# A change to a kernel

A Trainium2 kernel in Tile for eight cores. Each change is traced through the code before it is run; then its result is given, and at the end why.

## The inputs

From the reference program:

~~~python
kernel_name = 'mk_audio_tower_d1_tok_audfeat512_r4_aff45f'
~~~

The reference program's inputs, by name, type and shape, before any split over the cores:

~~~text
x: bfloat16 [32, 256, 64]
L0_tok_W: bfloat16 [128, 320]
L0_tok_b: bfloat16 [128]
L0_tok_gamma: bfloat16 [128]
L0_tok_beta: bfloat16 [128]
L0_attn_qkv_w: bfloat16 [128, 384]
L0_attn_qkv_b: bfloat16 [384]
L0_attn_rpb: bfloat16 [16, 25]
L0_attn_proj_w: bfloat16 [128, 128]
L0_attn_proj_b: bfloat16 [128]
L0_ffn_Wg: bfloat16 [128, 8]
L0_ffn_bg: bfloat16 [8]
L0_ffn_W1: bfloat16 [8, 128, 512]
L0_ffn_b1: bfloat16 [8, 512]
L0_ffn_W2: bfloat16 [8, 512, 128]
L0_ffn_b2: bfloat16 [8, 128]
~~~

## The kernel

This version passes the check below. Lines that stand in the diff are not repeated here, as marked.

~~~python
from concourse import bass, mybir
from concourse.libnrt import PhysicalAddress, get_dma_mask_from_physical, logical_to_physical_core_id
A = mybir.AluOpType
F = mybir.ActivationFunctionType
# ... lines 5 to 11 stand in the diff
    return {"x": (("core_a", "core_b", "hbm"), None, None)}
def ov(ap, off, dims):
    return bass.AP(ap.tensor, ap.offset + off, [list(ap.ap[0])] + [list(d) for d in dims])
def slot_of(gi):
    return 4 * (gi // 4) + SLOT_OF[gi % 4]
def row(ap):
    return ap.rearrange("(o c) -> o c", o=1)
def kernel(tc, ins, outs):
    nc = tc.nc
    v, s, g, pe = nc.vector, nc.scalar, nc.gpsimd, nc.tensor
    out = outs[0]
    x = ins["x"]
    with tc.sbuf_pool(name="sb", bufs=1) as sb, tc.psum_pool(name="ps", bufs=1) as ps:
        def T(shape, dt=BF, name=None, bufs=1):
            return sb.tile(shape, dt, name=name, tag=name, bufs=bufs)
        def P(name, dt=F32):
            return ps.tile([128, 512] if dt == F32 else [128, 1024], dt, name=name, tag="mm", bufs=4)
        def P2(name):
            return ps.tile([128, 2, 512], F32, name=name, tag="big", bufs=2)
        with tc.manual_schedule():
            xs = T([128, 576], name="xs")
            xall = x[:, :, :].rearrange("b t d -> (b t d)")
            base = bass.AP(xall.tensor, xall.offset, [[512, 127], [1, 576]])
            nc.sync.dma_start(out=xs[0:127, :], in_=base)
            wn = T([128, 320], name="wn")
            nc.scalar.dma_start(out=wn[:], in_=ins["L0_tok_W"][:, :])
            nc.scalar.dma_start(out=xs[127:128, 0:512], in_=row(xall[127 * 512 : 128 * 512]))
            nc.gpsimd.dma_start(out=xs[127:128, 512:576], in_=row(xall[0:64]))
            s.preload_act_table_set("natural_log_exp_and_others")
            prow = T([8, 128], name="prow")
            nc.sync.dma_start(out=prow[0:1, :], in_=row(ins["L0_tok_b"][:]))
            nc.sync.dma_start(out=prow[1:2, :], in_=row(ins["L0_tok_gamma"][:]))
            nc.sync.dma_start(out=prow[2:3, :], in_=row(ins["L0_tok_beta"][:]))
            nc.sync.dma_start(out=prow[3:6, :], in_=ins["L0_attn_qkv_b"][:].rearrange("(a c) -> a c", a=3))
            nc.sync.dma_start(out=prow[6:7, :], in_=row(ins["L0_attn_proj_b"][:]))
            qkvw = T([128, 384], name="qkvw")
            nc.sync.dma_start(out=qkvw[:], in_=ins["L0_attn_qkv_w"][:, :])
            pw = T([128, 128], name="pw")
            nc.sync.dma_start(out=pw[:], in_=ins["L0_attn_proj_w"][:, :])
            wg = T([128, 8], name="wg")
            nc.sync.dma_start(out=wg[:], in_=ins["L0_ffn_Wg"][:, :])
            bg = T([128, 8], name="bg")
# ... lines 54 to 59 stand in the diff
            g.memset(idf[:], 0.0)
            g.affine_select(out=idf[:], in_=idf[:], pattern=[[-1, 128]], compare_op=A.not_equal, fill=1.0, base=0, channel_multiplier=1)
            rp = T([128, 25], name="rp")
            rsrc = ins["L0_attn_rpb"][:, :]
            g.dma_start(out=rp[:], in_=bass.AP(rsrc.tensor, rsrc.offset, [[0, 8], [25, 16], [1, 25]]))
            eps = T([128, 1], F32, name="eps")
# ... lines 66 to 71 stand in the diff
            v.tensor_copy(idb[:], idf[:])
            nidb = T([128, 128], name="nidb")
            v.tensor_scalar(nidb[:], idf[:], -1.0, None, A.mult)
            cen = T([128, 128], F32, name="cen")
            v.tensor_scalar(cen[:], idf[:], -1.0 / 128, None, A.add)
            ncen = T([128, 128], F32, name="ncen")
            v.tensor_scalar(ncen[:], cen[:], -1.0, None, A.mult)
            sel = T([16, 2], F32, name="sel")
            v.tensor_reduce(sel[:], ov(idf[0:16, 0:16], 0, [[1, 2], [2, 8]]), X.X, A.add)
            v.tensor_scalar(sel[:], sel[:], 0.125, None, A.mult)
            hs = T([128, 2, 32], name="hs")
            g.memset(hs[:], 1.0)
# ... lines 84 to 92 stand in the diff
            g.tensor_copy(rb[:, 0:13, :], ov(rp[:], 6, [[1, 13], [0, 63]]))
            for lo in (0, 64):
                for l in range(6):
                    g.tensor_copy(rb[lo : lo + 16, 0:13, l], rp[lo : lo + 16, 12 - l : 25 - l])
            for lo in (32, 96):
                for l in range(57, 63):
                    g.tensor_copy(rb[lo : lo + 16, 0:13, l], rp[lo : lo + 16, 62 - l : 75 - l])
            wp = ps.tile([128, 512], F32, name="wp", tag="big", bufs=2)
            for _ in range(6):
                pe.matmul(wp[:], warm[:, 0:128], warm[:], start=True, stop=True)
            tw = P("tw", BF)
            for k in range(3):
                n = 128 if k < 2 else 64
                pe.transpose(tw[0:n, 128 * k : 128 * k + 128], wn[:, 128 * k : 128 * k + n], idb[:])
            wT = T([128, 3, 128], name="wT")
            cols = T([128, 8], F32, name="cols")
            x2 = [T([128, 512], name=f"x2{h}") for h in range(2)]
            txs = []
            for h in range(2):
                tx8 = P(f"tx8{h}", BF)
                for j in range(8):
                    pe.transpose(tx8[:, 64 * j : 64 * j + 64], xs[64 * h : 64 * h + 64, 64 * j : 64 * j + 128], idb[64 * h : 64 * h + 64, 64 * h : 64 * h + 64])
                txs.append(tx8[:, 0:512].rearrange("p (a c) -> p c a", a=8))
            pt = P("pt", BF)
            pe.transpose(pt[:, 0:7], prow[0:7, :], idb[0:7, 0:7])
            for _ in range(2):
                pe.matmul(wp[:], warm[:, 0:128], warm[:], start=True, stop=True)
            v.tensor_copy(wT[:, 0:2, :], tw[:, 0:256].rearrange("p (a c) -> p a c", a=2))
            v.tensor_copy(wT[0:64, 2, :], tw[0:64, 256:384])
            v.tensor_copy(x2[0][:].rearrange("p (c a) -> p c a", a=8), txs[0])
            s.copy(x2[1][:].rearrange("p (c a) -> p c a", a=8), txs[1])
            v.tensor_copy(cols[:, 0:7], pt[:, 0:7])
            bst = T([128, 4, 6], F32, name="bst")
            for b in range(4):
                cp = P("cp")
                for k in range(3):
                    n = 128 if k < 2 else 64
                    o = 256 * (b % 2) + 2 * k
                    pe.matmul(cp[:, 0:252], wT[0:n, k, :], x2[b // 2][0:n, o : o + 252], start=(k == 0), stop=(k == 2))
                yo = 252 * (b % 2)
                s.activation(yf[:, b // 2, yo : yo + 252], cp[:, 0:252], F.Relu, bias=cols[:, 0:1])
                v.bn_stats(bst[:, b, :], yf[:, b // 2, yo : yo + 252])
            for h in range(2):
                g.tensor_copy(yb[:, h, 0:504], yf[:, h, 0:504])
            Ss = {}
            def bias(hf):
                S = Ss[hf] = P2("S")
                for a in range(2):
                    pe.matmul(S[:, a, 0:441], idb[:], rb[:, 7 * a : 7 * a + 7, :].rearrange("p j l -> p (j l)"), start=True, stop=False, skip_group_check=True)
            bias(0)
            bias(1)
            sm = T([128, 2], F32, name="sm")
            hs4 = T([128, 2, 4, 32], name="hs4")
            g.tensor_copy(hs4[:], ov(hs[:], 0, [[32, 2], [0, 4], [1, 32]]))
            wgf = T([128, 8], F32, name="wgf")
            g.tensor_copy(wgf[:], wg[:])
            dg = T([128, 136], F32, name="dg")
            g.tensor_copy(dg[:, 0:128], idf[:])
            pwg = T([128, 136], name="pwg")
            g.tensor_copy(pwg[:, 0:128], pw[:])
            bqs = T([128, 1], F32, name="bqs")
            sc = 8.0 ** -0.5
            g.tensor_scalar(bqs[:], cols[:, 3:4], sc, None, A.mult)
            v.bn_aggr(sm[:], bst[:])
            v.scalar_tensor_tensor(sm[:, 1:2], sm[:, 0:1], sm[:, 0:1], sm[:, 1:2], A.mult, A.add)
            tps = P("tps")
            pe.transpose(tps[0:2, 0:128], sm[:], idf[:])
            mine = T([2, 128], F32, name="mine")
            v.tensor_copy(mine[:], tps[0:2, 0:128])
            every = T([16, 128], F32, name="every")
            with tc.collective(replica_groups=GROUPS, shared_outs=[every[:]], sems=1) as cc:
                inc = cc.remote_dma_broadcast_einops(every[:], mine[:], remote_sem=cc.sems[0], repeat="R p c -> S (R p) c")
                cc.wait_inc(cc.sems[0], inc, acquire=[every[:]])
            w1 = T([128, 8, 512], name="w1")
            g.dma_start(out=w1[:], in_=ins["L0_ffn_W1"][:, :, :].rearrange("e h i -> h e i"))
            w2 = T([128, 8, 4, 128], name="w2")
            g.dma_start(out=w2[:], in_=ins["L0_ffn_W2"][:, :, :].rearrange("e (i c) h -> i e c h", c=4))
            es = T([128, 2, 128], name="es")
            te = P("te", BF)
            for par in range(2):
                pe.transpose(te[:, 128 * par : 128 * par + 128], hs4[:, par, :, :].rearrange("p r c -> p (r c)"), idb[:])
# ... lines 174 to 184 stand in the diff
            gp2 = P("gp2")
            pe.matmul(gp2[:, 0:8], pwTf[:], dg[:, 128:136], start=True, stop=True)
            s.copy(pwg[:, 128:136], gp2[:, 0:8])
            stp = P("stp")
            pe.matmul(stp[:, 0:2], every[:], sel[:], start=True, stop=True)
            st = T([128, 2], F32, name="st")
            v.tensor_copy(st[:], stp[:, 0:2])
            nv = T([128, 1], F32, name="nv")
            v.scalar_tensor_tensor(nv[:], st[:, 0:1], st[:, 0:1], st[:, 1:2], A.mult, A.subtract)
            s.activation(nv[:], nv[:], F.Ln, scale=-1.0, bias=eps[:])
            s.activation(nv[:], nv[:], F.Exp, scale=-0.5)
            acen = T([128, 128], name="acen")
            v.tensor_scalar(acen[:], cen[:], nv[:], cols[:, 1:2], A.mult, A.mult)
            ca = T([128, 1], F32, name="ca")
            v.tensor_tensor(ca[:], nv[:], cols[:, 1:2], A.mult)
            ncc = T([128, 1], F32, name="ncc")
            v.scalar_tensor_tensor(ncc[:], ca[:], st[:, 0:1], cols[:, 2:3], A.mult, A.subtract)
            ccen = T([128, 1], F32, name="ccen")
            dga = T([128, 136], F32, name="dga")
            cpbb = T([128, 128], F32, name="cpbb")
            cbt = T([128, 136], F32, name="cbt")
            npc = T([128, 1], F32, name="npc")
# ... lines 207 to 212 stand in the diff
                v.tensor_copy(ccen[:], ccp[:, 0:1])
            def token_const():
                cbp = P("cbp")
                pe.matmul(cbp[:, 0:136], cpbb[:], dg[:], start=True, stop=True)
                v.tensor_copy(cbt[:], cbp[:, 0:136])
            qkvs, prs, ps_, pns, pxs, h1s, xts, cbs = {}, {}, {}, {}, {}, {}, {}, {}
            xns, hps, rstds, qks, mxs = {}, {}, {}, {}, {}
            for h in range(2):
                qkvs[h] = T([128, 3, 504], name=f"qkv{h}")
                xns[h] = T([128, 504], name=f"xn{h}")
                prs[h] = T([128, 13, 504], name=f"pr{h}")
                pxs[h] = T([128, 13, 504], name=f"px{h}")
            def ln_h(hf, b):
                o = 252 * b
                hp = hps[hf, b] = P("hp")
                pe.matmul(hp[:, 0:252], acen[:], yb[:, hf, o : o + 252], start=True, stop=True)
            def ln_a(hf, b):
                hp = hps[hf, b]
                sq = T([128, 252], name="sq", bufs=2)
                s.activation(sq[:], hp[:, 0:252], F.Square, bias=ccen[:])
                pe.matmul(hp[:, 256:508], mo[:], sq[:], start=True, stop=True, skip_group_check=True)
            def ln_b(hf, b):
                hp = hps[hf, b]
                rstd = rstds[hf, b] = T([128, 252], F32, name="rstd", bufs=2)
                s.activation(rstd[:], hp[:, 256:508], F.Ln, bias=eps[:])
                s.activation(rstd[:], rstd[:], F.Exp, scale=-0.5)
            def ln_c(hf, b):
                o = 252 * b
                xn = xns[hf]
                v.scalar_tensor_tensor(xn[:, o : o + 252], hps[hf, b][:, 0:252], ccen[:], rstds[hf, b][:], A.add, A.mult)
                for i in range(2):
                    qk = qks[hf, b, i] = P("qk")
                    pe.matmul(qk[:, 0:252], qkvw[:, 128 * i : 128 * i + 128], xn[:, o : o + 252], start=True, stop=True)
                s.activation(qkvs[hf][:, 0, o : o + 252], qks[hf, b, 0][:, 0:252], F.Identity, bias=bqs[:], scale=sc)
            def ln_d(hf, b):
                o = 252 * b
                v.tensor_scalar(qkvs[hf][:, 1, o : o + 252], qks[hf, b, 1][:, 0:252], cols[:, 4:5], None, A.add)
            def val(hf):
                vv = P("vv")
                pe.matmul(vv[:, 0:504], qkvw[:, 256:384], xns[hf][:], start=True, stop=True)
                s.activation(qkvs[hf][:, 2, :], vv[:, 0:504], F.Identity, bias=cols[:, 5:6])
            def product(hf, b, a):
                pr, q0, k0, o = prs[hf], qkvs[hf][:, 0, :], qkvs[hf][:, 1, :], 252 * b
                nj, j0 = 7 - a, 7 * a
                g.tensor_tensor(ov(pr[:], 504 * j0 + o, [[504, nj], [246, 2], [1, 6]]), ov(q0, o, [[0, nj], [246, 2], [1, 6]]), ov(k0, o + j0, [[1, nj], [239, 2], [0, 6]]), A.mult)
                v.tensor_tensor(ov(pr[:], 504 * j0 + o + 6, [[504, nj], [1, 240]]), ov(q0, o + 6, [[0, nj], [1, 240]]), ov(k0, o + j0, [[1, nj], [1, 240]]), A.mult)
            def score(hf, b, a):
                S, pr, nj = Ss[hf], prs[hf], 7 - a
                for gi in (0, 2, 1, 3):
                    gi = gi + 4 * b
                    slot = slot_of(gi)
                    pb = 32 * (slot // 2)
                    pe.matmul(S[pb : pb + 32, a, 0 : 63 * nj].rearrange("p (j l) -> p j l", j=nj), hs[:, slot % 2, :], pr[:, 7 * a : 7 * a + nj, 63 * gi : 63 * gi + 63], start=False, stop=False, skip_group_check=True)
            def soft_a(hf):
                S = Ss[hf]
                mx = T([128, 63], name="mx", bufs=2)
                v.tensor_reduce(mx[:], S[:, :, 0:441].rearrange("p a (j l) -> p l a j", j=7), X.XY, A.max)
                mxs[hf] = mx
            def soft_m(hf):
                S, mx = Ss[hf], mxs[hf]
                for a in range(2):
                    pe.matmul(S[:, a, 0:441].rearrange("p (j l) -> p j l", j=7), nidb[:], ov(mx[:], 0, [[0, 7], [1, 63]]), start=False, stop=True, skip_group_check=True)
            def soft_e(hf):
                p_ = ps_[hf] = T([128, 2, 441], name="p_", bufs=2)
                s.activation(p_[:], Ss[hf][:, :, 0:441], F.Exp)
            def soft_s(hf):
                pf = ps_[hf][:].rearrange("p a c -> p (a c)")
                smp = P("smp")
                for j in range(13):
                    pe.matmul(smp[:, 0:63], idb[:], pf[:, 63 * j : 63 * j + 63], start=(j == 0), stop=(j == 12))
                ps_[hf, 1] = smp
            def soft_c(hf):
                pf = ps_[hf][:].rearrange("p a c -> p (a c)")
                rs = T([128, 63], name="rs", bufs=2)
                with nc.allow_low_precision("softmax weights are bf16"):
                    v.reciprocal(rs[:], ps_[hf, 1][:, 0:63])
                pn = pns[hf] = T([128, 13, 63], name="pn", bufs=2)
                v.tensor_tensor(pn[:], pf[:, 0:819].rearrange("p (j l) -> p j l", j=13), ov(rs[:], 0, [[0, 13], [1, 63]]), A.mult)
            def expand(hf, a, part):
                pn, px, nj = pns[hf], pxs[hf], 7 - a
                for slot in ORDER[4 * part : 4 * part + 4]:
                    gi = [k for k in range(8) if slot_of(k) == slot][0]
                    pb = 32 * (slot // 2)
                    ex = P("ex")
                    pe.matmul(ex[:, 0 : 63 * nj], es[pb : pb + 32, slot % 2, :], pn[pb : pb + 32, 7 * a : 7 * a + nj, :].rearrange("p j l -> p (j l)"), start=True, stop=True, tile_position=(pb, 0))
                    s.copy(px[:, 7 * a : 7 * a + nj, 63 * gi : 63 * gi + 63], ex[:, 0 : 63 * nj].rearrange("p (j l) -> p j l", j=nj))
            def weigh(hf, a, bs=(0, 1)):
# ... lines 300 to 309 stand in the diff
                for blk in range(4):
                    pe.matmul(tk[0:126, blk, 0:136], yf[:, hf, blk : blk + 501 : 4], dga[:], start=(blk % 2 == 0), stop=False, skip_group_check=True)
            def project(hf, a, blks):
# ... lines 313 to 319 stand in the diff
                st2 = T([126, 4, 6], F32, name=f"st2{hf}")
                mv2 = T([126, 4, 2], F32, name=f"mv2{hf}")
                for blk in range(4):
                    v.tensor_tensor(h1[:, blk, :], tk[0:126, blk, 0:136], cbt[0:126, :], A.add)
                for blk in range(4):
                    v.bn_stats(st2[:, blk, :], h1[:, blk, 0:128])
                for blk in range(4):
                    v.bn_aggr(mv2[:, blk, :], st2[:, blk, :])
                rs2 = T([126, 4], F32, name=f"rs2{hf}")
# ... lines 329 to 401 stand in the diff
                    lg0 = (arm.logical - rank) % 128
                    def phys(lg):
                        return logical_to_physical_core_id(lg, arm.node_id_4, trn_type="TRN2")
                    me, root = phys(lg0 + rank), phys(lg0)
                    assert me == arm.pa.phys
                    pa = PhysicalAddress.from_phys(root)
                    cc.remote_dma(
                        gath[hf][:, rank, :].bitcast(BF),
                        og[hf][:].rearrange("p a c -> p (a c)"),
                        remote_sem=cc.sems[hf],
                        pid=pa.pnc,
                        routing_id=pa.rid,
                        dma_engine_mask=get_dma_mask_from_physical(me, root),
                    )
                    if rank == 0:
                        total = sum(bin(get_dma_mask_from_physical(phys(lg0 + r), root)).count("1") for r in range(8))
                        cc.wait_inc(cc.sems[hf], total, acquire=[gath[hf][:]])
            def store(hf):
                of = out[:, :, :].rearrange("b t c -> (b t c)").rearrange("(r h p f) -> h p r f", r=8, h=2, p=126)
                gv = gath[hf][:].bitcast(BF)
                nc.sync.dma_start(out=of[hf, :, 0:4, :], in_=gv[:, 0:4, :])
                nc.sync.dma_start(out=of[hf, :, 4:8, :], in_=gv[:, 4:8, :])
            ln_h(0, 0)
            ln_h(0, 1)
            centre()
            ln_a(0, 0)
            ln_a(0, 1)
            ln_b(0, 0)
            ln_b(0, 1)
            ln_c(0, 0)
            ln_c(0, 1)
            ln_d(0, 0)
            product(0, 0, 0)
            product(0, 0, 1)
            ln_d(0, 1)
            val(0)
            ln_h(1, 0)
            ln_h(1, 1)
            ln_a(1, 0)
            ln_a(1, 1)
            ln_b(1, 0)
            ln_b(1, 1)
            score(0, 0, 0)
            score(0, 0, 1)
            product(0, 1, 0)
            score(0, 1, 0)
            product(0, 1, 1)
            score(0, 1, 1)
            soft_a(0)
            soft_m(0)
            soft_e(0)
            ln_c(1, 0)
            ln_c(1, 1)
            ln_d(1, 0)
            ln_d(1, 1)
            soft_s(0)
            product(1, 0, 0)
            soft_c(0)
            expand(0, 0, 0)
            val(1)
            product(1, 0, 1)
            product(1, 1, 0)
            expand(0, 0, 1)
            score(1, 0, 0)
            score(1, 0, 1)
            weigh(0, 0, (0,))
            product(1, 1, 1)
            expand(0, 1, 0)
            score(1, 1, 0)
            score(1, 1, 1)
            token_const()
            weigh(0, 0, (1,))
            soft_a(1)
            expand(0, 1, 1)
            soft_m(1)
            soft_e(1)
            residual(0)
            weigh(0, 1, (0,))
            soft_s(1)
            project(0, 0, (0, 1))
            soft_c(1)
            weigh(0, 1, (1,))
            expand(1, 0, 0)
            project(0, 0, (2, 3))
            project(0, 1, (0, 1))
            expand(1, 0, 1)
            project(0, 1, (2, 3))
# ... lines 489 to 524 stand in the diff
~~~

## The check

Each version is built for the chip and then run in the instruction-level simulator with its race detector on. The run must end, and the outputs must be finite and agree with the reference within bounds. A version can fail by a data race, a semaphore race, a deadlock, NaN or inf, wrong values, a read of memory that it has not written, or a refusal by the build. The simulator fills memory that was never written with NaN and refuses most reads of bytes that still belong to an earlier tile. Tile gives a tile its slot at its first write; tiles of one tag take their slots in the order in which the code first writes them, while other ready work may be reordered; a deadlock over slots is found when the kernel is built. The race detector takes semaphore waits and drains, with what follows from them, as order. Queue order serves between TensorE's matmuls and transposes, except in the row-tile case below; on another engine it does not order a compute instruction's write after an earlier compute instruction's read, whatever the distance. It also counts as data races, when nothing orders them, two engines on one PSUM bank and 32-partition quadrant, reads included; two matmuls from different row tiles of one tiling mode into one bank and quadrant; and two Pool instructions in which different Q7 cores both read or both write the same 16 partitions, the cores being counted from each operand's start partition. A wait on an engine's compute instruction covers its earlier compute instructions. Most reads of SBUF or PSUM bytes last written under another tensor's name are refused, padding included.

## Change 1, to the kernel above

~~~diff
--- before.py
+++ after.py
@@ -5,7 +5,13 @@
 X = mybir.AxisListType
 BF = mybir.dt.bfloat16
 F32 = mybir.dt.float32
+F16 = mybir.dt.float16
+I32 = mybir.dt.int32
+U16 = mybir.dt.uint16
+CAP = 224
+NSLOT = 8 * CAP
 GROUPS = [list(range(8))]
+ENGINES = [mybir.EngineType.PE, mybir.EngineType.Activation, mybir.EngineType.DVE]
 SLOT_OF = [0, 1, 3, 2]
 ORDER = (0, 2, 1, 3, 4, 6, 5, 7)
 def input_shard_spec():
@@ -54,6 +60,8 @@
             nc.sync.dma_start(out=bg[:], in_=row(ins["L0_ffn_bg"][:]).to_broadcast([128, 8]))
             b1n = T([8, 512], name="b1n")
             nc.sync.dma_start(out=b1n[:], in_=ins["L0_ffn_b1"][:, :])
+            b1r = T([1, 8, 512], name="b1r")
+            nc.sync.dma_start(out=b1r[:], in_=ins["L0_ffn_b1"][:, :].rearrange("(o e) i -> o e i", o=1))
             b2 = T([8, 128], name="b2")
             nc.sync.dma_start(out=b2[:], in_=ins["L0_ffn_b2"][:, :])
             idf = T([128, 128], F32, name="idf")
@@ -66,6 +74,8 @@
             v.memset(eps[:], 1e-5)
             warm = T([128, 512], name="warm")
             v.memset(warm[:], 0.0)
+            onesw = T([1, 256], name="onesw")
+            v.memset(onesw[:], 1.0)
             mo = T([128, 128], name="mo")
             v.memset(mo[:], 1.0 / 128)
             idb = T([128, 128], name="idb")
@@ -84,9 +94,38 @@
             for par in range(2):
                 g.affine_select(out=hs[:, par, :], in_=hs[:, par, :], pattern=[[-8, 32]], compare_op=A.is_ge, fill=0.0, base=128 * par, channel_multiplier=1)
                 g.affine_select(out=hs[:, par, :], in_=hs[:, par, :], pattern=[[8, 32]], compare_op=A.is_ge, fill=0.0, base=7 - 128 * par, channel_multiplier=-1)
+            ltb = T([126, 126], name="ltb")
+            onesb = T([126, 126], name="onesb")
+            tok = T([126, 8], F16, name="tok")
+            iot = T([126, 128], F16, name="iot")
+            expc = T([126, 8], F32, name="expc")
+            half = T([126, 64], F16, name="half")
+            repl = T([126, 8, 16], F16, name="repl")
+            idh = T([126, 126], F16, name="idh")
+            par_i = T([126, 1], I32, name="par_i")
+            par_f = T([126, 1], F32, name="par_f")
+            mks = [T([126, 2, 5, 8], name=f"mk{h}") for h in range(2)]
+            idxs = [T([128, NSLOT // 16 + 1], U16, name=f"idx{h}") for h in range(2)]
+            def dispatch_constants():
+                g.tensor_copy(idh[:], idf[0:126, 0:126])
+                g.memset(onesb[:], 1.0)
+                g.affine_select(out=ltb[:], in_=onesb[:], pattern=[[1, 126]], compare_op=A.is_gt, fill=0.0, base=0, channel_multiplier=-1)
+                g.iota(tok[:], [[0, 2], [126, 4]], base=0, channel_multiplier=1, allow_small_or_imprecise_dtypes=True)
+                g.iota(iot[:], [[1, 128]], base=0, channel_multiplier=0, allow_small_or_imprecise_dtypes=True)
+                g.iota(expc[:], [[CAP, 8]], base=0, channel_multiplier=0, allow_small_or_imprecise_dtypes=True)
+                g.memset(half[:], 1.0)
+                g.affine_select(out=half[:], in_=half[:], pattern=[[-2, 64]], compare_op=A.is_ge, fill=0.0, base=0, channel_multiplier=1)
+                g.affine_select(out=half[:], in_=half[:], pattern=[[2, 64]], compare_op=A.is_ge, fill=0.0, base=1, channel_multiplier=-1)
+                g.iota(par_i[:], [[0, 1]], base=0, channel_multiplier=1)
+                g.iota(repl[:], [[-1, 8], [1, 16]], base=0, channel_multiplier=0, allow_small_or_imprecise_dtypes=True)
+                for h in range(2):
+                    g.memset(mks[h][:, :, 4, :], 0.0)
+                    g.memset(idxs[h][:, NSLOT // 16 :], 0.0)
+                v.tensor_scalar(par_i[:], par_i[:], 1, 3, A.bitwise_and, A.logical_shift_left)
+                v.tensor_copy(par_f[:], par_i[:])
+                v.tensor_scalar(repl[:], repl[:], par_f[:], None, A.is_equal)
             yf = T([128, 2, 512], F32, name="yf")
             yb = T([128, 2, 512], name="yb")
-            pv = [T([128, 13, 512], name=f"pv{h}") for h in range(2)]
             gath = [T([126, 8, 256], F32, name=f"gath{h}") for h in range(2)]
             rb = T([128, 14, 63], name="rb")
             g.memset(rb[:, 13, :], -30000.0)
@@ -174,11 +213,14 @@
             pe.transpose(te[:, 256:384], pw[:], idb[:])
             for c in range(4):
                 pe.transpose(te[:, 512 + 8 * c : 520 + 8 * c], b1n[:].rearrange("e (i c) -> e c i", c=4)[:, c, :], idb[0:8, 0:8])
+            pe.transpose(te[:, 544:552], b2[:], idb[0:8, 0:8])
+            b2t = T([128, 8], F32, name="b2t")
             b1 = T([128, 4, 8], F32, name="b1")
             pwTf = T([128, 128], F32, name="pwTf")
             s.copy(pwTf[:], te[:, 256:384])
             s.copy(es[:], te[:, 0:256].rearrange("p (a c) -> p a c", a=2))
             s.copy(b1[:].rearrange("p c e -> p (c e)"), te[:, 512:544])
+            s.copy(b2t[:], te[:, 544:552])
             gp = P("gp")
             pe.matmul(gp[:, 0:8], cen[:], wgf[:], start=True, stop=True)
             s.copy(dg[:, 128:136], gp[:, 0:8])
@@ -207,6 +249,7 @@
             g.tensor_tensor(npc[:], cols[:, 6:7], ncc[:], A.subtract)
             g.tensor_copy(cpbb[:], npc[:].to_broadcast([128, 128]))
             g.tensor_scalar(dga[:], dg[:], ca[:], None, A.mult)
+            dispatch_constants()
             def centre():
                 ccp = P("ccp")
                 pe.matmul(ccp[:, 0:1], ncen[:], ncc[:], start=True, stop=True)
@@ -300,10 +343,9 @@
                 px, v0, nj, j0 = pxs[hf], qkvs[hf][:, 2, :], 7 - a, 7 * a
                 for b in bs:
                     o = 252 * b
-                    g.tensor_tensor(ov(pv[hf][:], 512 * j0 + o, [[512, nj], [246, 2], [1, 6]]), ov(px[:], 504 * j0 + o, [[504, nj], [246, 2], [1, 6]]), ov(v0, o + j0, [[1, nj], [239, 2], [0, 6]]), A.mult)
-                    v.tensor_tensor(ov(pv[hf][:], 512 * j0 + o + 6, [[512, nj], [1, 240]]), ov(px[:], 504 * j0 + o + 6, [[504, nj], [1, 240]]), ov(v0, o + j0, [[1, nj], [1, 240]]), A.mult)
+                    g.tensor_tensor(ov(px[:], 504 * j0 + o, [[504, nj], [246, 2], [1, 6]]), ov(px[:], 504 * j0 + o, [[504, nj], [246, 2], [1, 6]]), ov(v0, o + j0, [[1, nj], [239, 2], [0, 6]]), A.mult)
+                    v.tensor_tensor(ov(px[:], 504 * j0 + o + 6, [[504, nj], [1, 240]]), ov(px[:], 504 * j0 + o + 6, [[504, nj], [1, 240]]), ov(v0, o + j0, [[1, nj], [1, 240]]), A.mult)
             tks, lns = {}, {}
-            accs = [T([126, 4, 128], F32, name=f"acc{h}") for h in range(2)]
             def residual(hf):
                 tk4 = tks[hf] = P2("tk")
                 tk = tk4[:].rearrange("p a (b c) -> p (a b) c", b=2)
@@ -313,7 +355,7 @@
                 tk = tks[hf][:].rearrange("p a (b c) -> p (a b) c", b=2)
                 for blk in blks:
                     for j in range(7 * a, 13 if a else 7):
-                        pe.matmul(tk[0:126, blk, 0:136], pv[hf][:, j, blk : blk + 501 : 4], pwg[:], start=False, stop=(j == 12), skip_group_check=True)
+                        pe.matmul(tk[0:126, blk, 0:136], pxs[hf][:, j, blk : blk + 501 : 4], pwg[:], start=False, stop=(j == 12), skip_group_check=True)
             def norm2_a(hf):
                 tk = tks[hf][:].rearrange("p a (b c) -> p (a b) c", b=2)
                 h1 = h1s[hf] = T([126, 4, 136], F32, name=f"h1{hf}")
@@ -329,73 +371,172 @@
                 s.activation(rs2[:], mv2[:, :, 1], F.Ln, bias=eps[0:126, :])
                 s.activation(rs2[:], rs2[:], F.Exp, scale=-0.5)
                 lns[hf] = (mv2, rs2)
-            def norm2_b(hf):
+            lgs, mxs2, sls, flags, x2ns, wts, idx2s, hts, gt = {}, {}, {}, {}, {}, {}, {}, {}, {}
+            xgs, yts = {}, {}
+            for h in range(2):
+                xgs[h] = T([128, NSLOT + 16], name=f"xg{h}")
+                yts[h] = T([128, NSLOT], name=f"yt{h}")
+                idx2s[h] = T([128, 63], U16, name=f"idy{h}")
+                xts[h] = T([128, 504], name=f"xt{h}")
+            def select(hf):
+                h1, mk = h1s[hf], mks[hf]
+                rs2 = lns[hf][1]
+                lg = lgs[hf] = T([126, 4, 8], F32, name=f"lg{hf}")
+                v.tensor_tensor(lg[:], h1[:, :, 128:136], ov(rs2[:], 0, [[1, 4], [0, 8]]), A.mult)
+                v.tensor_tensor(lg[:], lg[:], ov(bg[0:126, :], 0, [[0, 4], [1, 8]]), A.add)
+                m12 = mxs2[hf] = T([126, 2, 4], F32, name=f"m12{hf}")
+                v.tensor_reduce(m12[:, 0, :], lg[:], X.X, A.max)
+                v.tensor_tensor(mk[:, 0, 0:4, :], lg[:], ov(m12[:], 0, [[1, 4], [0, 8]]), A.is_ge)
+                l2 = T([126, 4, 8], F32, name=f"l2{hf}")
+                v.scalar_tensor_tensor(l2[:], mk[:, 0, 0:4, :], -1e30, lg[:], A.mult, A.add)
+                v.tensor_reduce(m12[:, 1, :], l2[:], X.X, A.max)
+                v.tensor_tensor(mk[:, 1, 0:4, :], lg[:], ov(m12[:], 4, [[1, 4], [0, 8]]), A.is_ge)
+                rk = sls[hf] = P("rk")
+                sel_ = mk[:, 1, :, :].rearrange("p a e -> p (a e)")
+                pe.matmul(rk[0:126, 0:40], ltb[:], sel_, start=True, stop=False, skip_group_check=True)
+                for d in range(1, 5):
+                    pe.matmul(rk[0:126, 8 * d : 40], onesb[:], sel_[:, 0 : 40 - 8 * d], start=False, stop=(d == 4), skip_group_check=True)
+            def normalize(hf):
                 h1 = h1s[hf]
                 mv2, rs2 = lns[hf]
                 x2n = T([126, 4, 128], name=f"x2n{hf}")
+                tx = P("tx", BF)
                 for blk in range(4):
                     v.tensor_scalar(x2n[:, blk, :], h1[:, blk, 0:128], mv2[:, blk, 0:1], rs2[:, blk : blk + 1], A.subtract, A.mult)
-                tx = P("tx", BF)
-                for blk in range(4):
                     pe.transpose(tx[:, 126 * blk : 126 * blk + 126], x2n[:, blk, :], idb[0:126, 0:126])
-                xt = xts[hf] = T([128, 504], name=f"xt{hf}")
-                v.tensor_copy(xt[:], tx[:, 0:504])
-            def route(hf):
-                h1 = h1s[hf]
-                mv2, rs2 = lns[hf]
-                lg = T([126, 4, 8], F32, name=f"lg{hf}")
-                v.tensor_tensor(lg[:], h1[:, :, 128:136], ov(rs2[:], 0, [[1, 4], [0, 8]]), A.mult)
-                v.tensor_tensor(lg[:], lg[:], ov(bg[0:126, :], 0, [[0, 4], [1, 8]]), A.add)
-                m1 = T([126, 4], F32, name=f"m1{hf}")
-                v.tensor_reduce(m1[:], lg[:], X.X, A.max)
-                v.tensor_tensor(lg[:], lg[:], ov(m1[:], 0, [[1, 4], [0, 8]]), A.subtract)
-                ee = T([126, 4, 8], F32, name=f"ee{hf}")
-                s.activation(ee[:], lg[:], F.Exp)
-                l2 = T([126, 4, 8], F32, name=f"l2{hf}")
-                v.tensor_scalar(l2[:], lg[:], 0.0, -1e30, A.is_ge, A.mult)
-                v.tensor_tensor(l2[:], l2[:], lg[:], A.add)
-                m2 = T([126, 4], F32, name=f"m2{hf}")
-                v.tensor_reduce(m2[:], l2[:], X.X, A.max)
-                se = T([126, 4], F32, name=f"se{hf}")
-                v.tensor_reduce(se[:], ee[:], X.X, A.add)
-                v.reciprocal(se[:], se[:])
-                cb = cbs[hf] = T([126, 4, 8], F32, name=f"cb{hf}")
-                v.tensor_tensor(cb[:], lg[:], ov(m2[:], 0, [[1, 4], [0, 8]]), A.is_ge)
-                v.tensor_tensor(cb[:], cb[:], ee[:], A.mult)
-                v.tensor_tensor(cb[:], cb[:], ov(se[:], 0, [[1, 4], [0, 8]]), A.mult)
-            def bias2(hf):
-                cb = cbs[hf]
+                v.tensor_copy(xts[hf][:], tx[:, 0:504])
+            def slots(hf):
+                rk, mk = sls[hf], mks[hf]
+                sl = T([126, 4, 8], F32, name=f"sl{hf}")
+                rk4 = rk[0:126, 0:32].rearrange("p (a e) -> p a e", a=4)
+                v.tensor_scalar(sl[:], rk4, float(CAP), 8192.0, A.is_ge, A.mult)
+                v.tensor_tensor(sl[:], sl[:], ov(expc[:], 0, [[0, 4], [1, 8]]), A.add)
+                v.tensor_tensor(sl[:], rk4, sl[:], A.add)
+                fm = T([1, 1], F32, name=f"fm{hf}")
+                flag = flags[hf] = T([1, 1], I32, name=f"flag{hf}")
+                v.tensor_reduce(fm[:], rk[0:1, 32:40], X.X, A.max)
+                t2 = T([126, 2, 4, 8], F32, name=f"t2{hf}")
+                v.tensor_tensor(t2[:], mk[:, :, 0:4, :], ov(sl[:], 0, [[0, 2], [8, 4], [1, 8]]), A.mult)
+                s_ = T([126, 8], F32, name=f"s_{hf}")
+                v.tensor_reduce(s_[:].rearrange("p (a b) -> p a b", a=2), t2[:], X.X, A.add)
+                v.tensor_tensor(s_[:, 4:8], s_[:, 4:8], s_[:, 0:4], A.subtract)
+                si = T([126, 2, 8], I32, name=f"si{hf}")
+                v.tensor_copy(si[:, 0, :], s_[:])
+                v.tensor_scalar(si[:, 1, :], si[:, 0, :], 4, None, A.logical_shift_right)
+                v.tensor_scalar(si[:, 0, :], si[:, 0, :], 15, None, A.bitwise_and)
+                lh = T([126, 2, 8], F16, name=f"lh{hf}")
+                v.tensor_copy(lh[:], si[:])
+                ob = T([126, 8, 16], F16, name=f"ob{hf}")
+                v.tensor_tensor(ob[:], ov(iot[:], 0, [[0, 8], [1, 16]]), ov(lh[:], 0, [[1, 8], [0, 16]]), A.is_equal)
+                v.tensor_tensor(ob[:], ob[:], ov(tok[:], 0, [[1, 8], [0, 16]]), A.mult)
+                nq = NSLOT // 16
+                oa = T([126, 8, nq], F16, name=f"oa{hf}")
+                v.tensor_tensor(oa[:], ov(iot[:], 0, [[0, 8], [1, nq]]), ov(lh[:], 8, [[1, 8], [0, nq]]), A.is_equal)
+                ix = P("ix")
+                for k in range(8):
+                    pe.matmul(ix[0:nq, 0:16], oa[:, k, :], ob[:, k, :], start=(k == 0), stop=(k == 7))
+                ixr = T([nq, 8, 16], F16, name=f"ixr{hf}")
+                v.tensor_copy(ixr[:], ov(ix[0:nq, :], 0, [[0, 8], [1, 16]]))
+                ix2 = P("ix2")
+                pe.matmul(ix2[:, 0:nq], ixr[:].rearrange("p r c -> p (r c)"), idh[0:nq, 0:nq], start=True, stop=True)
+                v.tensor_copy(idxs[hf][:, 0:nq], ix2[:, 0:nq])
+                for k0, n in ((0, 672), (42, 672), (84, 449)):
+                    g.indirect_copy(xgs[hf][:, 16 * k0 : 16 * k0 + n], xts[hf][:], idxs[hf][:, k0 : k0 + (n + 15) // 16], True)
+                v.tensor_scalar(flag[:], fm[:], float(CAP) + 0.5, None, A.is_ge)
+                sc16 = T([126, 8], F16, name=f"sc{hf}")
+                v.tensor_scalar(sc16[:], s_[:], float(NSLOT - 1), None, A.min)
+                wy = T([126, 8, 63], F16, name=f"wy{hf}")
+                v.tensor_tensor(wy[:], ov(half[:], 0, [[0, 8], [1, 63]]), ov(sc16[:], 0, [[1, 8], [0, 63]]), A.mult)
+                iy = P("iy")
+                for k in range(8):
+                    pe.matmul(iy[0:63, 0:16], wy[:, k, :], repl[:, k, :], start=(k == 0), stop=(k == 7))
+                iyr = T([63, 8, 16], F16, name=f"iyr{hf}")
+                v.tensor_copy(iyr[:], ov(iy[0:63, :], 0, [[0, 8], [1, 16]]))
+                iy2 = P("iy2")
+                pe.matmul(iy2[:, 0:63], iyr[:].rearrange("p r c -> p (r c)"), idh[0:63, 0:63], start=True, stop=True)
+                v.tensor_copy(idx2s[hf][:], iy2[:, 0:63])
+            ees = {}
+            def weights(hf):
+                lg, m12 = lgs[hf], mxs2[hf]
+                lm = T([126, 4, 9], F32, name=f"lm{hf}")
+                v.tensor_tensor(lm[:, :, 0:8], lg[:], ov(m12[:], 0, [[1, 4], [0, 8]]), A.subtract)
+                v.tensor_tensor(lm[:, :, 8], m12[:, 1, :], m12[:, 0, :], A.subtract)
+                ee = ees[hf] = T([126, 4, 9], F32, name=f"ee{hf}")
+                s.activation(ee[:], lm[:], F.Exp)
+                w = wts[hf] = T([126, 2, 4], F32, name=f"wt{hf}")
+                v.tensor_reduce(w[:, 0, :], ee[:, :, 0:8], X.X, A.add)
+                v.reciprocal(w[:, 0, :], w[:, 0, :])
+                v.tensor_tensor(w[:, 1, :], ee[:, :, 8], w[:, 0, :], A.mult)
+            def wcol(e, c):
+                return w1[:, e, :].rearrange("p (i c) -> p c i", c=4)[:, c, :]
+            def up(hf, e):
+                ht = hts[hf, e] = T([128, 4, CAP], name="hs_", bufs=3)
+                rhs = xgs[hf][:, CAP * e : CAP * e + CAP]
+                for q in range(2):
+                    fp = P("fp")
+                    for c in (2 * q, 2 * q + 1):
+                        o = CAP * (c % 2)
+                        if q == 0:
+                            pe.matmul(fp[:, o : o + CAP], b1r[0:1, e, :].rearrange("p (i c) -> p c i", c=4)[:, c, :], onesw[0:1, 0:CAP], start=(c == 0), stop=False, skip_group_check=True)
+                        pe.matmul(fp[:, o : o + CAP], wcol(e, c), rhs, start=(q == 1 and c == 2), stop=True, skip_group_check=True)
+                    if q == 0:
+                        s.activation(ht[:, 0:2, :], fp[:, 0 : 2 * CAP].rearrange("p (a c) -> p a c", a=2), F.Gelu_apprx_tanh)
+                    else:
+                        for c in (2, 3):
+                            s.activation(ht[:, c, :], fp[:, CAP * (c - 2) : CAP * (c - 1)], F.Gelu_apprx_tanh, bias=b1[:, c, e : e + 1])
+            def down(hf, e):
+                ht = hts[hf, e]
+                yp = P2("yp")
+                for c in range(4):
+                    pe.matmul(yp[:, 0, 0:CAP], w2[:, e, c, :], ht[:, c, :], start=(c == 0), stop=(c == 3))
+                v.tensor_scalar(yts[hf][:, CAP * e : CAP * e + CAP], yp[:, 0, 0:CAP], b2t[:, e : e + 1], None, A.add)
+            accs = [T([126, 4, 128], F32, name=f"acc{h}") for h in range(2)]
+            og = [T([126, 4, 128], name=f"og{h}") for h in range(2)]
+            def combine(hf):
+                yg = T([128, 1008], name=f"yg{hf}")
+                g.indirect_copy(yg[:], yts[hf][:], idx2s[hf][:], True)
+                tr = P("tr", BF)
+                w = wts[hf]
+                for blk in range(4):
+                    for k in range(2):
+                        cbk = 4 * k + blk
+                        pe.transpose(tr[0:126, 128 * cbk : 128 * cbk + 128], yg[:, cbk : cbk + 1001 : 8], idb[:])
+                for blk in range(4):
+                    v.scalar_tensor_tensor(accs[hf][:, blk, :], tr[0:126, 128 * blk : 128 * blk + 128], w[:, 0, blk : blk + 1], h1s[hf][:, blk, 0:128], A.mult, A.add)
+                    v.scalar_tensor_tensor(og[hf][:, blk, :], tr[0:126, 512 + 128 * blk : 640 + 128 * blk], w[:, 1, blk : blk + 1], accs[hf][:, blk, :], A.mult, A.add)
+            def dense(hf):
+                cb = T([126, 4, 8], F32, name="cb")
+                v.tensor_tensor(cb[:], mks[hf][:, 1, 0:4, :], ees[hf][:, :, 0:8], A.mult)
+                v.tensor_tensor(cb[:], cb[:], ov(wts[hf][:], 0, [[1, 4], [0, 8]]), A.mult)
                 ct = P("ct")
                 for blk in range(4):
                     pe.transpose(ct[0:8, 126 * blk : 126 * blk + 126], cb[:, blk, :], idf[0:126, 0:126])
-                cbT = T([8, 504], name=f"cbT{hf}")
+                cbT = T([8, 504], name="cbT")
                 v.tensor_copy(cbT[:], ct[0:8, 0:504])
                 yb2 = P("yb2")
                 for blk in range(4):
                     pe.matmul(yb2[0:126, 128 * blk : 128 * blk + 128], cbT[:, 126 * blk : 126 * blk + 126], b2[:], start=(blk == 0), stop=True, skip_group_check=True)
-                v.tensor_tensor(accs[hf][:], yb2[0:126, :].rearrange("p (a c) -> p a c", a=4), h1s[hf][:, :, 0:128], A.add)
-            hts = {}
-            ys = {}
-            def up(hf, e, c):
-                if c == 0:
-                    hts[hf, e] = T([128, 4, 504], name="ht", bufs=3)
-                ht = hts[hf, e]
-                fp = P("fp")
-                lhs = w1[:, e, :].rearrange("p (i c) -> p c i", c=4)[:, c, :]
-                pe.matmul(fp[:, 0:504], lhs, xts[hf][:], start=True, stop=True)
-                s.activation(ht[:, c, :], fp[:, 0:504], F.Gelu_apprx_tanh, bias=b1[:, c, e : e + 1])
-            og = [T([126, 4, 128], name=f"og{h}") for h in range(2)]
-            def down(hf, e, c):
-                ht, cb, acc = hts[hf, e], cbs[hf], accs[hf]
-                if c == 0:
-                    ys[hf, e] = P2("y2")
-                yp = ys[hf, e][0:126, 0, :].rearrange("p (a c) -> p a c", a=4)
-                for blk in range(4):
-                    pe.matmul(yp[:, blk, :], ht[:, c, 126 * blk : 126 * blk + 126], w2[:, e, c, :], start=(c == 0 and blk == 0), stop=(c == 3), skip_group_check=True)
-                if c == 3:
+                acc = accs[hf]
+                v.tensor_tensor(acc[:], yb2[0:126, :].rearrange("p (a c) -> p a c", a=4), h1s[hf][:, :, 0:128], A.add)
+                for e in range(8):
+                    ht = T([128, 4, 504], name="ht", bufs=2)
+                    for c in range(4):
+                        fp = P("fd")
+                        pe.matmul(fp[:, 0:504], wcol(e, c), xts[hf][:], start=True, stop=True)
+                        s.activation(ht[:, c, :], fp[:, 0:504], F.Gelu_apprx_tanh, bias=b1[:, c, e : e + 1])
+                    yp = P2("yd")[0:126, 0, :].rearrange("p (a c) -> p a c", a=4)
+                    for c in range(4):
+                        for blk in range(4):
+                            pe.matmul(yp[:, blk, :], ht[:, c, 126 * blk : 126 * blk + 126], w2[:, e, c, :], start=(c == 0 and blk == 0), stop=(c == 3), skip_group_check=True)
                     for blk in range(4):
                         dst = og[hf][:, blk, :] if e == 7 else acc[:, blk, :]
                         v.scalar_tensor_tensor(dst, yp[:, blk, :], cb[:, blk, e : e + 1], acc[:, blk, :], A.mult, A.add)
+            def fallback(hf):
+                with tc.If(flagv[hf] > 0):
+                    dense(hf)
+            flagv = {}
+            def load_flag(hf):
+                flagv[hf] = nc.values_load(flags[hf][:], engines=ENGINES, min_val=0, max_val=1)
             def ship(cc, hf):
                 for arm in tc.SwitchCoreId([mybir.EngineType.Pool], n=512):
                     rank = arm.logical % 8
@@ -489,36 +630,44 @@
             weigh(1, 0, (0,))
             norm2_a(0)
             expand(1, 1, 0)
-            norm2_b(0)
+            select(0)
+            normalize(0)
             residual(1)
-            route(0)
             weigh(1, 0, (1,))
+            slots(0)
+            expand(1, 1, 1)
             project(1, 0, (0, 1, 2, 3))
-            expand(1, 1, 1)
-            for c in range(4):
-                up(0, 0, c)
             weigh(1, 1, (0,))
             weigh(1, 1, (1,))
-            bias2(0)
             project(1, 1, (0, 1, 2, 3))
+            weights(0)
             norm2_a(1)
-            for c in range(4):
-                up(0, 1, c)
-                down(0, 0, c)
-            norm2_b(1)
-            route(1)
+            select(1)
+            weights(1)
+            up(0, 0)
+            normalize(1)
+            up(0, 1)
+            down(0, 0)
+            slots(1)
             for h in range(2):
                 g.memset(gath[h][:], 0.0)
-            bias2(1)
-            seq = [(h, e) for h in range(2) for e in range(8)]
+            for e in range(2, 8):
+                up(0, e)
+                down(0, e - 1)
             with tc.collective(replica_groups=GROUPS, shared_outs=[gath[0][:], gath[1][:]], sems=2) as cc:
-                for i, (h, e) in enumerate(seq):
-                    if i == 0:
-                        continue
-                    for c in range(4):
-                        if i < 15:
-                            up(*seq[i + 1], c)
-                        down(h, e, c)
-                    if e == 7:
-                        ship(cc, h)
-                        store(h)
+                up(1, 0)
+                down(0, 7)
+                combine(0)
+                load_flag(0)
+                load_flag(1)
+                fallback(0)
+                ship(cc, 0)
+                store(0)
+                for e in range(1, 8):
+                    up(1, e)
+                    down(1, e - 1)
+                down(1, 7)
+                combine(1)
+                fallback(1)
+                ship(cc, 1)
+                store(1)
~~~

### Trace

1. The hunks in order.
 - Constants: F16, I32, U16, CAP=224, NSLOT=1792, ENGINES.
 - Loads: `b1r` [1,8,512] by sync DMA.
 - `onesw` [1,256].
 - Dispatch constants: `ltb`, `onesb`, `tok`, `iot`, `expc`, `half`, `repl`, `idh`, `par_i`, `par_f`, `mks`, `idxs`; `pv` goes.
 - `te[:,544:552]` and `b2t`.
 - The `dispatch_constants()` call.
 - `weigh` works in place on `px`, and `project` reads `pxs`.
 - Routing, gather, `up`, `down`, `combine`, `dense` and `fallback` replace `norm2_b`, `route`, `bias2` and the old expert loop. Tags: `mm` (4 banks), `big` (2 slots of 2 banks), `hs_`, `ht`.
 - The call order at the end.

2. Space. The printed tiles of the old version come to about 181 KB per partition: `pr`, `px` 52,416; `pv` 26,624; `gath` 16,384; `w1`, `w2` 16,384; old `ht` 12,096; the rest smaller. Removed: `pv` 26,624 and `ht` 12,096. Added: `b1r` 8,192; `xg` 7,232; `yt` 7,168; `hs_` 5,376; new `ht` 8,064; `yg` 4,032; `oa` 3,584; `wy` 2,016; about 7 KB of small tiles. The net is near +14 KB, about 195 KB against roughly 208 KiB (212,992 B). Unprinted lines hold some small tiles; the margin is over 5 KiB. PSUM stays 4 + 4 banks.

3. `weigh` in place. Pool writes columns o..o+5 and o+246..o+251; Vector writes o+6..o+245. Do they overlap? For o=252 Pool has 252..257 and 498..503, Vector 258..497: disjoint. Each output address equals its `px` input address, so no shifted overlap arises. `project` reads `blk : blk+501 : 4`, last column 503, and `expand` with 8 gi of 63 columns fills 504. Every byte is written under `px`.

4. `te[:,544:552]`: `b1n` transposes end at 520+24=544, so the ranges meet without overlap; 8 bf16 columns form aligned pairs. The bank holds 1024 bf16.

5. Ranks. `ltb` keeps j-p>0, so row p counts for later tokens j. `rk` opens with start=True over 40 columns. d=1 adds `sel_[:,0:32]` at 8; d=2 adds 24 columns at 16; d=4 adds 8 columns at 32. Block 4 of `mk` is memset to 0, so columns 32:40 receive all four blocks: the expert totals. Rank 0..223 fits in 224 slots, and the flag fires at a total of 225 or more (`CAP + 0.5`).

6. Slots. `sl` is rank + 224e, plus 8192 on overflow. `s_[:,4:8]` sums both picks and subtracts the first. The split is q=slot>>4 and r=slot&15. Slot 1791 gives 111 and 15; `iot` reaches 127. An overflow slot has q≥512 and matches nothing. Are F16 values exact? Tokens ≤503 and slots ≤1791 lie below 2048, so yes. An empty slot gets index 0, which is a valid column of `xt`.

7. Gather. Index columns: 0:42 for 672, 42:84 for 672, then 84:113 for 449 (464//16=29). `idxs` has 113 columns; `g.memset(idxs[h][:, NSLOT // 16 :], 0.0)` fills column 112, and `ix2` fills 0:112. The output ends at 1344+449=1793 of 1808. `up` reads 0..1791. All is written. Each instruction starts at partition 0, so Q7 cores keep their own 16 partitions.

8. Return index. `half` keeps p in {2c,2c+1}; `repl` puts r=k+8*(p&1). Position 16c+r equals 8p+k. `combine` reads `yg[:, cbk : cbk+1001 : 8]`: 126 elements, last 7+1000=1007, the end of `yg`. k=4*pick+blk agrees with `tok` and `s_`. The index is clamped to 1791, which expert 7 wrote in `yt`.

9. `up`, e=0. q=0: the bias matmul c=0 has start=True and clears the bank's bits; its data matmul adds. c=1: the bias matmul has start=False on cleared bits, so by the Trainium skill's PSUM page it overwrites, and the data then adds. q=1: c=2 starts, c=3 overwrites on cleared bits. Columns 0:224 and 224:448 fit one bank. K=1 and K=128: are these two row tiles of one tiling mode? K=1 starts at row 0, and the other spans the array; not two row tiles of one mode. Bias comes through `b1r` for c=0,1 and through `b1` for c=2,3, each once. `down` adds `b2t`; the weights then multiply y+b2, as the former `bias2` did by `cb`.

10. Pool tag `mm` with a held tile. `select(1)` writes `rk`; then come fp, fp, `tx`, fp, fp, and only `slots(1)` reads `rk`. Does the fifth tile wait on `rk`? PE would then wait for Vector's `slots(1)` reads, which stand behind `down(0,0)`'s Vector add, which waits on PE: a cycle under strict rotation. Slots come from a free pool, though; the first fp is read by the activation already written before, so its slot is free and no cycle forms. For hf=0, `rk` and `tx` are followed by `ix`, `ix2`, `iy`, and `rk` is last read before `ix`. `big`: `tk1` is first written after S1's `soft_e(1)`; the first `yp` comes after `norm2_a(1)`.

11. Operands. Each Vector instruction reads at most one PSUM tensor: `v.tensor_tensor(sl[:], rk4, sl[:])`, and `combine` with `tr`. No Pool instruction touches PSUM. Bitwise operations are on I32. `tr` uses 8×128=1024 bf16 columns, one bank. The new `tensor_reduce` outputs are F32, so they meet no low-precision check.

12. Combine weights: the first is 1/Σexp(lg-m1), the second exp(m2-m1) times it. `ees` and `wts` are written before `dense` and `combine` use them. `accs` is written per blk before the second operation reads it; `og` follows.

13. Fallback. `dense` uses only PE, Activation and Vector, the three engines of ENGINES. Both flags are written by `slots` before `load_flag`. If not taken, `og` holds `combine`'s result; if taken, e=7 rewrites it from `acc` started at `h1` plus the bias term. `ship` comes after and reads `og`; semaphores around the If are Tile's to place. `cb`, `cbT` and `ht` are first written inside the branch that reads them.

14. Removed code: the old `up`/`down` waits go with their tiles. `gath` memset still precedes the collective. `ship` still increments `cc.sems[hf]` with a separate semaphore per half, waited at the total; unchanged.

15. Weighed: indices, bits, bytes and orders close. The riskiest new access is the held `rk` bank in step 10, closed by the allocation of slots from a free pool; next is the 449-element gather, closed by the memset of column 112. The forecast is that the version runs and agrees with the reference.

Verdict before the run: it passes the check (chance of passing: 68 in 100).

### Result

The version passed the check.

## Why change 1 passed

A near version deadlocked:

~~~text
concourse.bass_interp.DeadlockException: Deadlock detected!
Tile w1_937 (needed by I-938, InstTensorReduce from kernel.py::467) is waiting for a slot of tag 'w1' (without tag= or offset=, a tile's tag is its name) of pool 'sb' (bufs=1); all of that tag's slots are held by w1_304.
If the tiles on a line above must be live at the same time, raise bufs= for their tag or give some of them another tag.
Core 0, ins I-939, InstReciprocal from kernel.py::468 deadlocked waiting for instruction I-938, InstTensorReduce from kernel.py::467 to complete in instruction I-939
[cut]
~~~

From that version to this one:

~~~diff
--- before.py
+++ after.py
@@ -464,5 +464,5 @@
                 ee = ees[hf] = T([126, 4, 9], F32, name=f"ee{hf}")
                 s.activation(ee[:], lm[:], F.Exp)
-                w = wts[hf] = T([126, 2, 4], F32, name=f"w{hf}")
+                w = wts[hf] = T([126, 2, 4], F32, name=f"wt{hf}")
                 v.tensor_reduce(w[:, 0, :], ee[:, :, 0:8], X.X, A.add)
                 v.reciprocal(w[:, 0, :], w[:, 0, :])
~~~

The easiest place to break is a tile name. `T` passes `tag=name`, so in pool `sb` a name is also a slot group, with `bufs=1` by default. The FFN weights are `w1 = T([128, 8, 512], name="w1")`. The near version named the routing weights `name=f"w{hf}"`: "w0" for half 0, but "w1" for half 1.

The message says exactly this: `w1_937`, needed by the InstTensorReduce, which is `v.tensor_reduce(w[:, 0, :], ee[:, :, 0:8], X.X, A.add)`, waits for the one slot of tag 'w1', held by `w1_304`. The InstReciprocal after it waits on that reduce.

`weights(1)` is called before `up(0, 0)`. All the matmuls that read the FFN weights through `wcol` are therefore written after the second tile's first write; under `tc.manual_schedule()` Vector keeps its written order, so `slots(1)`, whose indices the gather for `up(1, e)` needs, stands behind the blocked reduce, and the old tile cannot be released before it. Raising the slot count or changing the tag would end the wait.

`name=f"wt{hf}"` gives "wt0" and "wt1". No other printed tile has these names, so both tiles live side by side. The rule, that a tile without another tag shares slots by its name, comes from `T` and the message. The near version was refused while building, so nothing of it reached a chip.

The trace in hindsight. One sentence is false: step 2 says that unprinted lines hold some small tiles, but every marked gap of the kernel stands whole in the diff. The forecast was right, but no step tested the name that broke the near version. Step 1 lists pool tags `mm`, `big`, `hs_`, `ht`; step 10 tests only `mm` and `big`; step 12 treats `wts` for values alone. The f-string names built in `sb` were not compared with older names such as "w1".

Step 10 came nearest, testing a tile held across later first writes. Its order for `rk` of half 1 (fp, fp, `tx`, fp, fp) recounts correctly, and the pass settles that no slot cycle forms. Step 2's old total of about 181 KB thus needs no allowance for unprinted tiles; the build settles that space suffices. The taken branch of `fallback`: not run, as far as the result shows.

To carry over. When a change adds tiles whose names are built from a loop or half index, and the name serves as the tag, write out each resulting name and compare it with every existing name in that pool, especially single-slot weights that are read later.
